# A uniform per-group rate for the one-hot pick units, and a later place in the loop for the edge matmul and its bias step

A Trainium2 kernel in Tile, reviewed for correctness before it was run.

## The reference

~~~python
import numpy as np
import jax
import jax.numpy as jnp
def _softmax(x, axis=-1):
    return jax.nn.softmax(x, axis=axis)
def _gelu(x):
    return jax.nn.gelu(x, approximate=True)
def _silu(x):
    return jax.nn.silu(x)
def _sigmoid(x):
    return jax.nn.sigmoid(x)
def _layernorm(x, axis=-1, eps=1e-05):
    m = jnp.mean(x, axis=axis, keepdims=True)
    v = jnp.var(x, axis=axis, keepdims=True)
    return (x - m) / jnp.sqrt(v + eps)
def _scatter_add(tgt, idx, src, axis=0):
    return tgt.at[idx].add(src)
def _segment_sum(src, seg, n):
    return jax.ops.segment_sum(src, seg, n)
kernel_name = 'mk_gnn_resnorm_d1_gnn_r8_220b8f'
def setup_inputs(seed: int=0):
    np.random.seed(seed)
    _w = jnp.asarray
    def _rec_inputs():
        import jax
        import jax.numpy as jnp
        _gk = jax.random.key(seed)
        x = -0.0005121 + 1.001 * jax.random.normal(jax.random.fold_in(_gk, 1), (6250, 64), jnp.float32)
        _s = jax.random.randint(jax.random.fold_in(_gk, 2), (100000,), 0, 6250, jnp.int32)
        _d = jax.random.randint(jax.random.fold_in(_gk, 3), (100000,), 0, 6250, jnp.int32)
        _loop = jnp.arange(6250, dtype=jnp.int32)
        src = jnp.concatenate([_s, _d, _loop])
        dst = jnp.concatenate([_d, _s, _loop])
        _o = jnp.argsort(dst, stable=True)
        src = src[_o]
        dst = dst[_o]
        edge_attr_64 = -8.16379e-05 + 0.999858 * jax.random.normal(jax.random.fold_in(_gk, 11), (206250, 64), jnp.float32)
        return (x, src, dst, edge_attr_64)
    x, src, dst, edge_attr_64 = _rec_inputs()
    def _L0_gnn_setup():
        import jax, jax.numpy as jnp
        import numpy as np
        N = 6250
        EG = 200000
        IN = 64
        OUT = 64
        H = 4
        D = OUT // H
        key = jax.random.key(seed)
        ks = jax.random.split(key, 12)
        s = 1.0 / np.sqrt(IN)
        return {'x': jax.random.normal(ks[0], (N, IN), jnp.float32), 'edge_attr': jax.random.normal(ks[1], (EG, IN), jnp.float32), 'edge_index': jax.random.randint(ks[2], (2, EG), 0, N, jnp.int32), 'Wq': jax.random.uniform(ks[3], (OUT, IN), jnp.float32, -s, s), 'bq': jax.random.uniform(ks[4], (OUT,), jnp.float32, -s, s), 'Wk': jax.random.uniform(ks[5], (OUT, IN), jnp.float32, -s, s), 'bk': jax.random.uniform(ks[6], (OUT,), jnp.float32, -s, s), 'We': jax.random.uniform(ks[7], (OUT, IN), jnp.float32, -s, s), 'be': jax.random.uniform(ks[8], (OUT,), jnp.float32, -s, s), 'Wv': jax.random.uniform(ks[9], (OUT, IN), jnp.float32, -s, s), 'bv': jax.random.uniform(ks[10], (OUT,), jnp.float32, -s, s)}
    _L0_gnn_all = _L0_gnn_setup()
    _L0_gnn_in = {k: v for k, v in _L0_gnn_all.items() if k in ('Wq', 'bq', 'Wk', 'bk', 'We', 'be', 'Wv', 'bv')}
    del _L0_gnn_all
    return {'x': x, 'src': src, 'dst': dst, 'edge_attr_64': edge_attr_64, 'L0_gnn_Wq': _L0_gnn_in['Wq'], 'L0_gnn_bq': _L0_gnn_in['bq'], 'L0_gnn_Wk': _L0_gnn_in['Wk'], 'L0_gnn_bk': _L0_gnn_in['bk'], 'L0_gnn_We': _L0_gnn_in['We'], 'L0_gnn_be': _L0_gnn_in['be'], 'L0_gnn_Wv': _L0_gnn_in['Wv'], 'L0_gnn_bv': _L0_gnn_in['bv']}
def reference(x, src, dst, edge_attr_64, L0_gnn_Wq, L0_gnn_bq, L0_gnn_Wk, L0_gnn_bk, L0_gnn_We, L0_gnn_be, L0_gnn_Wv, L0_gnn_bv):
    import jax
    import jax.numpy as jnp
    def _L0_gnn_ref(x, edge_attr, edge_index, Wq, bq, Wk, bk, We, be, Wv, bv):
        import jax, jax.numpy as jnp
        import numpy as np
        N = 6250
        EG = 200000
        IN = 64
        OUT = 64
        H = 4
        D = OUT // H
        n = x.shape[0]
        Qh = (x @ Wq.T + bq).reshape(n, H, D)
        Kh = (x @ Wk.T + bk).reshape(n, H, D)
        Vh = (x @ Wv.T + bv).reshape(n, H, D)
        Ee = (edge_attr @ We.T + be).reshape(-1, H, D)
        src = edge_index[0]
        dst = edge_index[1]
        score = (Kh[src] * Qh[dst] * (1.0 / np.sqrt(D)) * Ee).sum(-1)
        score = jnp.exp(jnp.clip(score, -5.0, 5.0))
        msg = Vh[src] * score[..., None]
        wV = jax.ops.segment_sum(msg, dst, num_segments=n)
        return wV.reshape(n, H * D)
    edge_index = jnp.stack([src, dst])
    x = _layernorm(x + _L0_gnn_ref(x, edge_attr_64, edge_index, L0_gnn_Wq, L0_gnn_bq, L0_gnn_Wk, L0_gnn_bk, L0_gnn_We, L0_gnn_be, L0_gnn_Wv, L0_gnn_bv), axis=-1)
    return x
_drawn_inputs = setup_inputs
def setup_inputs(seed=0):
    import zlib
    import numpy as np
    out = dict(_drawn_inputs(seed))
    spreads = {}
    factors = {'L0_gnn_bq': 2.919}
    for name, (base, spread) in spreads.items():
        noise = np.random.default_rng([zlib.crc32(name.encode()), seed]).standard_normal(out[name].shape)
        drawn = base * np.exp(spread * noise) if base else spread * noise
        out[name] = jnp.asarray(drawn.astype(out[name].dtype))
    for name, factor in factors.items():
        out[name] = (out[name] * factor).astype(out[name].dtype)
    return out
~~~

## The kernel before

This version passed the check below.

Parts that the change does not touch are left out, as marked.

~~~python
from contextlib import ExitStack
import concourse.bass as bass
import concourse.tile as tile
from concourse import mybir
from concourse._compat import with_exitstack
F32 = mybir.dt.float32
BF16 = mybir.dt.bfloat16
I32 = mybir.dt.int32
AF = mybir.ActivationFunctionType
OP = mybir.AluOpType
AX = mybir.AxisListType
P = 128
N = 6250
C = 64
H = 4
D = C // H
E = 206250
T = -(-E // P)
G = 8
NG = -(-T // G)
STEPS = [(g, 2) for g in range(0, NG - 8, 2)] + [(g, 1) for g in range(NG - 8, NG)]
NS = len(STEPS)
NR2 = 112
ONES = NS - 8
WHOLE = NS - 2
LG = 2
RG = 16
NB = 50
NR = P * NB
RING = 8
STEP = 31
SLACK = 27
BATCHES = 16, 32, 42, 47
KEYS = 26 * 8
W = 42
CB = 10
KVB = 5
TB = 4
PAD = N
SPARE = N + 1
TABLES = 4
BIG = N // P
REST = N - BIG * P
def tiles_of(g):
    return min(G, T - g * G)
def tiles_in(s):
    return sum(tiles_of(g) for g in groups_of(s))
def groups_of(s):
    return range(STEPS[s][0], STEPS[s][0] + STEPS[s][1])
BATCH = 4
UNITS = NB // 2
MOST = 5
LEAD = 6
XG = 5
def first_unit(g):
    return UNITS * ((g - LEAD) // 3) + (0, 9, 17)[(g - LEAD) % 3]
def when(k):
    return max(g for g in range(LEAD + 3 * k // UNITS + 3) if first_unit(g) <= k)
LAST = max(m for m in range(1, NG) if when(UNITS * m - 1) + 8 < NG)
BEGIN = [when(UNITS * m) for m in range(LAST)]
READY = [when(UNITS * m + UNITS - 1) for m in range(LAST)]
PICKED = [(READY[m] + 4, READY[m] + 5) for m in range(LAST)]
ALL_PICKED = {g for pair in PICKED for g in pair}
assert len(ALL_PICKED) == 2 * LAST and min(ALL_PICKED) > XG
assert all(BEGIN[m + 1] > BEGIN[m] + 1 for m in range(LAST - 1))
def place_of(g):
    s = max(s for s in range(NS) if STEPS[s][0] <= g)
    return s, (g - STEPS[s][0]) * G
def is_picked(g, j):
    return g in ALL_PICKED and j >= tiles_of(g) - 2
def about_where(g):
    return STEP * g + g // 32
def layer_norm(nc, pool, acc, p, b):
    mean = pool.tile([P, b], F32, name="mean")[:p]
    nc.vector.tensor_reduce(mean, acc, axis=AX.X, op=OP.add)
    nc.vector.tensor_scalar(mean, mean, 1.0 / C, None, op0=OP.mult)
    nc.vector.tensor_sub(acc, acc, mean[:, :, None].to_broadcast([p, b, C]))
    sq = pool.tile([P, b, C], F32, name="sq")[:p]
    nc.scalar.activation(sq, acc, AF.Square)
    var = pool.tile([P, b], F32, name="var")[:p]
    nc.vector.tensor_reduce(var, sq, axis=AX.X, op=OP.add)
    nc.vector.tensor_scalar(var, var, 1.0 / C, 1e-5, op0=OP.mult, op1=OP.add)
    nc.scalar.activation(var, var, AF.Sqrt)
    nc.vector.reciprocal(var, var)
    nc.vector.tensor_mul(acc, acc, var[:, :, None].to_broadcast([p, b, C]))
@with_exitstack
def tile_gnn(ctx: ExitStack, tc: tile.TileContext, x, by_rows, xT, wT, bias, beT, weT, eT, src, src_rows, dst,
             dst_rows, out):
    nc = tc.nc
    consts = ctx.enter_context(tc.tile_pool(name="consts", bufs=1))
    dram = ctx.enter_context(tc.tile_pool(name="dram", bufs=1, space=bass.MemoryType.DRAM))
    ctx.enter_context(tc.manual_schedule())
    kv_tab = dram.tile([NR, 2 * C], F32, name="kv_tab")
    q3_tab = dram.tile([NR, 3 * C], BF16, name="q3_tab")
    key_tab = dram.tile([NR2, 2 * G * P], BF16, name="key_tab")
    kv_v = kv_tab.rearrange("(p b) c -> p b c", p=P)
    q3_v = q3_tab.rearrange("(p b) (i c) -> p b i c", p=P, i=3)
    src_i = consts.tile([P, T], I32, name="src_i")
    dst_i = consts.tile([P, T], I32, name="dst_i")
    kvs = [consts.tile([P, 2 * G, 2 * C], F32, name=f"kv{i}") for i in range(KVB)]
    def kv_of(g):
        s = max(s for s in range(NS) if STEPS[s][0] <= g)
        j = (g - STEPS[s][0]) * G
        return kvs[s % KVB][:, j:j + G, :]
    diff = consts.tile([P, P], I32, name="diff")
    nc.gpsimd.iota(diff, pattern=[[1, P]], base=0, channel_multiplier=-1)
    row_i = consts.tile([P, 1], I32, name="row_i")
    nc.gpsimd.iota(row_i, pattern=[[0, 1]], base=0, channel_multiplier=1)
    ident = consts.tile([P, P], F32, name="ident")
    ident_b = consts.tile([P, P], BF16, name="ident_b")
    row = consts.tile([P, 1], F32, name="row")
    row3 = consts.tile([P, 1], F32, name="row3")
    from_row = consts.tile([P, 1], F32, name="from_row")
    upper = consts.tile([P, 1], F32, name="upper")
    half_b = consts.tile([P, 1], BF16, name="half_b")
    row_b = consts.tile([P, 1], BF16, name="row_b")
    minus_row3 = consts.tile([P, 1], F32, name="minus_row3")
    one_p = consts.tile([P, 1], F32, name="one_p")
    ones_b = consts.tile([3, P], BF16, name="ones_b")
    key = consts.tile([P, T, 2], BF16, name="key")
    key_i = consts.tile([P, KEYS], I32, name="key_i")
    base = consts.tile([2, NR2], I32, name="base")
    above = consts.tile([P, 7, 32], F32, name="above")
    below = consts.tile([P, 7, 32], F32, name="below")
    n_wide = consts.tile([1, 1], I32, name="n_wide")
    we_sb = consts.tile([P, 2 * C], F32, name="we_sb")
    be_p = consts.tile([3, G, C], BF16, name="be_p")
    wkv = consts.tile([P, 2, 2 * C], F32, name="wkv")
    w2 = consts.tile([P, 2 * C], F32, name="w2")
    bkv_p = consts.tile([3, BATCH, 2 * C], BF16, name="bkv_p")
    parts = consts.tile([P, NB // 2, 3, 2, C], BF16, name="parts")
    be_col = consts.tile([P, 1], F32, name="be_col")
    acc = consts.tile([P, RING, C], F32, name="acc")
    loads = ctx.enter_context(tc.tile_pool(name="loads", bufs=4))
    windows = ctx.enter_context(tc.tile_pool(name="windows", bufs=8))
    B = BIG + 1
    y = consts.tile([P, B, C], F32, name="y")
    y_flat = y.rearrange("p b c -> p (b c)")
    early = y_flat.bitcast(BF16)
    early_to = [early[:3 * W, k * G * P:(k + 1) * G * P].rearrange("p (j e) -> p j e", j=G) for k in range(4)]
    early_from = early[:, 4 * G * P:4 * G * P + BATCH * P]
    early_odd = y_flat[:, 2 * G * P + BATCH * P // 2:][:, :BATCH * P].bitcast(I32)
    ET, QW, at = {}, {}, {}
    SRC, FROM, ODD, KB, TO = ({} for _ in range(5))
    def fetch_edges(q):
        lo, hi = q * LG * G // 2, min((q + 1) * LG * G, T) // 2
        et = loads.tile([P, LG * G // 2, P], F32, name="et")
        nc.sync.dma_start(et[:, :hi - lo, :], eT[:, lo:hi, :])
        for g in range(q * LG, min((q + 1) * LG, NG)):
            ET[g] = et[:, (g % LG) * G // 2:(g % LG + 1) * G // 2, :]
    def fetch_queries(g):
# ... lines 152 to 158 left out
        QW[g] = windows.tile([3 * W, C], BF16, name="qw")
        nc.sync.dma_start(QW[g], q3_tab[bass.ds(at[g], W), :].rearrange("n (i c) -> (n i) c", i=3))
    def fetch_sources(m, pool):
        if m < LAST:
            SRC[m] = pool.tile([P, BATCH * P], I32, name="srcs")
# ... lines 164 to 169 left out
    def fetch_keys(g, pool):
        n = tiles_of(g) * P
        KB[g] = pool.tile([3 * W, G * P], BF16, name="kb", bufs=4)
# ... lines 173 to 188 left out
    def gather_kv(g, j):
        t = g * G + j
        return nc.gpsimd.indirect_dma_start(
            out=kv_of(g)[:, j, :], out_offset=None, in_=kv_tab[:, :],
            in_offset=bass.IndirectOffsetOnAxis(ap=src_i[:, t:t + 1], axis=0))
    def lots(s):
        some = []
        for g in groups_of(s):
            js = [j for j in range(tiles_of(g)) if not is_picked(g, j)]
            some += [(g, js[:len(js) // 2]), (g, js[len(js) // 2:])]
        return some
    def alone(some):
        return [(g, [j]) for g, js in some for j in js]
    def behind(ins, other):
        tc.add_manual_dep(ins.ins, other.ins.name, mybir.DependencyInfo(
# ... lines 204 to 210 left out
    with tc.tile_pool(name="nodes", bufs=1) as nodes, \
            tc.tile_pool(name="chunks", bufs=2) as chunks, \
            tc.tile_pool(name="npsum", bufs=4, space=bass.MemoryType.PSUM) as npsum:
        about_i = nodes.tile([NG // 2, 2], I32, name="about_i")
        nc.gpsimd.iota(about_i, pattern=[[STEP, 2]], base=0, channel_multiplier=2 * STEP)
        from_i = nodes.tile([P, 7, 32], I32, name="from_i")
        nc.gpsimd.iota(from_i, pattern=[[32 * STEP + 1, 7], [STEP, 32]], base=P - SLACK,
                       channel_multiplier=0)
        over_i = nodes.tile([P, 6], I32, name="over_i")
        nc.gpsimd.iota(over_i, pattern=[[-16, 6]], base=-16, channel_multiplier=1)
        three_i = nodes.tile([P, W], I32, name="three_i")
# ... lines 222 to 224 left out
        src_x = nodes.tile([P, XG * G], I32, name="src_x")
        nc.scalar.dma_start(src_x, src[:, :XG * G])
        w_sb = nodes.tile([C + 1, 3 * C], F32, name="w_sb")
# ... lines 228 to 230 left out
        tab = tables.enter_context(tc.tile_pool(name="tables", bufs=1))
        xT_sb = tab.tile([C + 1, NR], F32, name="xT_sb")
        ones = tab.tile([NB - CB, P], F32, name="ones")
        ones_tab = dram.tile([NB - CB, P], F32, name="ones_tab")
        rows_i = tab.tile([NR2, 2, G * P], I32, name="rows_i")
        key_rows = tab.tile([NR2, 2, G * P], BF16, name="key_rows")
# ... lines 237 to 249 left out
        bkv_all = nodes.tile([P, 2 * C], F32, name="bkv_all")
        nc.sync.dma_start(bkv_all, bias[:, :2 * C].to_broadcast([P, 2 * C]))
        bkv_sb = nodes.tile([3, 2 * C], F32, name="bkv_sb")
        nc.sync.dma_start(bkv_sb, bias[:, :2 * C].to_broadcast([3, 2 * C]))
        be_sb = nodes.tile([3, C], F32, name="be_sb")
# ... lines 255 to 260 left out
        XS = [x_rows[:, g * G:(g + 1) * G, :] for g in range(XG - 1)]
        XS.append(nodes.tile([P, G, C], F32, name="xs"))
        first_tiles = [(g, j) for g in range(XG) for j in range(G)]
        mark = []
        def collect(g, j):
            ins = nc.gpsimd.indirect_dma_start(
                out=XS[g][:, j, :], out_offset=None, in_=x[:, :],
                in_offset=bass.IndirectOffsetOnAxis(ap=src_x[:, g * G + j:g * G + j + 1], axis=0))
            if mark:
                behind(ins, mark[-1])
        for _ in range(G):
            collect(*first_tiles.pop(0))
        about = nodes.tile([NG // 2, 2], F32, name="about")
        over = nodes.tile([P, 6], F32, name="over")
        more32 = nodes.tile([P, 1], F32, name="more32")
        three = nodes.tile([P, W], F32, name="three")
# ... lines 277 to 280 left out
        def expected():
            nc.vector.tensor_copy(about, about_i)
            nc.vector.tensor_scalar(over, over_i, -0.5, None, op0=OP.is_gt)
            nc.vector.tensor_reduce(more32, over, axis=AX.X, op=OP.add)
            nc.vector.tensor_scalar(about, about, more32[:NG // 2], None, op0=OP.add)
        def thirds_of():
            nc.vector.tensor_scalar(three, three_i, -0.5, None, op0=OP.is_gt)
# ... lines 288 to 298 left out
        def three_parts(out_, values, n, times):
            part = nodes.tile([3, n], BF16, name="part", bufs=2)
            mask = nodes.tile([3, 1], F32, name="mask", bufs=2)
            cut = nodes.tile([3, n], F32, name="cut", bufs=2)
# ... lines 303 to 315 left out
        most = nodes.tile([NR2, 2], F32, name="most")
        least = nodes.tile([NR2, 2], F32, name="least")
        def destinations():
            turned = npsum.tile([2, NR2], F32, name="ps")
# ... lines 320 to 323 left out
            off = nodes.tile([NG // 2, 2], F32, name="off")
            nc.vector.tensor_sub(about, least[:NG // 2], about)
            nc.vector.tensor_scalar(off, about, SLACK + 0.5, None, op0=OP.is_gt)
            nc.vector.tensor_add(most[:NG // 2], most[:NG // 2], off)
            nc.vector.tensor_scalar(off, about, -SLACK - 0.5, None, op0=OP.is_lt)
            nc.vector.tensor_add(most[:NG // 2], most[:NG // 2], off)
            wide = nodes.tile([NR2, 1], F32, name="wide")
            nc.vector.tensor_reduce(wide, most, axis=AX.X, op=OP.add)
            one = nodes.tile([NR2, 1], F32, name="one")
            nc.vector.memset(one, 1.0)
            for i in range(2):
                nc.vector.tensor_scalar(key_rows[:, i], rows_i[:, i], least[:, i:i + 1], 3.0,
                                        op0=OP.subtract, op1=OP.mult)
            return wide, one
        def masks():
            nc.vector.tensor_scalar(from_i, from_i, P - 1, None, op0=OP.bitwise_and)
            from_f = nodes.tile([P, 7, 32], F32, name="from_f")
# ... lines 341 to 343 left out
        q3 = nodes.tile([P, NB, 3, C], BF16, name="q3")
# ... lines 345 to 349 left out
        for i in range(NB // CB):
            bs = slice(i * CB, (i + 1) * CB)
            kv_sb = chunks.tile([P, CB, 2 * C], F32, name="kv_sb")
            for b in range(0, CB, 2):
                two = slice(i * CB + b, i * CB + b + 2)
                ps = npsum.tile([P, 2, 3 * C], F32, name="ps")
                for u in range(2):
                    c0 = (i * CB + b + u) * P
                    mark.append(nc.tensor.matmul(ps[:, u, :], xT_sb[:, c0:c0 + P], w_sb, start=True,
                                                 stop=True))
                nc.scalar.activation(kv_sb[:, b:b + 2, :], ps[:, :, :2 * C], AF.Copy)
                q = ps[:, :, 2 * C:]
                nc.scalar.activation(q3[:, two, 0], q, AF.Copy)
                nc.vector.tensor_sub(q, q, q3[:, two, 0])
                late.append((q, two))
                if len(late) > 1:
                    rest_of_q()
# ... lines 367 to 410 left out
        pw = npsum.tile([1, 1], F32, name="ps")
# ... lines 412 to 415 left out
        late_pool = later.enter_context(tc.tile_pool(name="later", bufs=1))
# ... lines 417 to 427 left out
        def x_turned(g, h):
            tp = npsum.tile([P, 2, P], F32, name="tp", bufs=2)
# ... lines 430 to 433 left out
            xe = nodes.tile([P, 2, P], F32, name="xe", bufs=2)
            nc.scalar.activation(xe, tp, AF.Copy)
            return xe
        def first_kv(g, h, xe):
            pv = npsum.tile([P, 4, 2 * C], F32, name="pv", bufs=2)
            for u in range(2):
                nc.tensor.matmul(pv[:, 2 * u:2 * u + 2, :], xe[:, u, :], wkv, start=True, stop=True)
            return nc.vector.tensor_add(kv_of(g)[:, 4 * h:4 * h + 4, :], pv,
                                        bkv_all[:, None, :].to_broadcast([P, 4, 2 * C]))
        def parts_of_x(i, part):
# ... lines 444 to 488 left out
    with tc.If(rv == 0) as branch:
        with tc.tile_pool(name="work", bufs=2) as work, \
                tc.tile_pool(name="accp", bufs=1) as accp, \
                tc.tile_pool(name="fixed", bufs=1, space=bass.MemoryType.PSUM) as fixed, \
                tc.tile_pool(name="psum", bufs=1, space=bass.MemoryType.PSUM) as psum:
            OH, OF, EB, TERM, MSG, SCORE, HOT = ({} for _ in range(7))
            still = fixed.tile([P, 4 * P], F32, name="still")
# ... lines 496 to 500 left out
            room = fixed.tile([P, 4 * P], F32, name="room")
            pa = room[:, :3 * C]
            sum_ = room[:, 3 * C:4 * C]
            px = [fixed.tile([P, 4 * P], F32, name=f"pick{k}") for k in range(2)]
            xs = [accp.tile([P, 4 * P], F32, name=f"x{k}") for k in range(2)]
            ee = fixed.tile([P, G // 2, P], F32, name="ee")
            qq = fixed.tile([P, G // 2, P], F32, name="qq")
            qe = [fixed.tile([P, G, C], F32, name=f"qe{k}") for k in range(2)]
            def rooms_of(m):
                return px[m % 2].rearrange("p (j c) -> p j c", j=BATCH)
            def pairs(ap):
                return ap.rearrange("p (a b) -> p a b", b=2)
            def from_odd():
                return (work.tile([P, BATCH * P], BF16, name="from"),
                        work.tile([P, BATCH * P], I32, name="odd", bufs=3))
            def pieces(g):
                some, k, end = [], max(first_unit(g), 0), min(first_unit(g + 1), UNITS * LAST)
                while k < end:
                    some.append((k, min(end, k + MOST, (k // UNITS + 1) * UNITS)))
                    k = some[-1][1]
                return some
            def hots(k, end):
                m, lo, hi = k // UNITS, k % UNITS, (end - 1) % UNITS + 1
                HOT[k] = work.tile([P, MOST, BATCH * P], BF16, name="hot", bufs=5)
                shape = [P, hi - lo, BATCH * P // 2, 2]
# ... lines 526 to 529 left out
            def by_two(todo):
                blocks = [(k, w, w + 1 == end) for k, end in todo for w in range(k, end)]
                return [blocks[i:i + 2] for i in range(0, len(blocks), 2)]
            def picks(todo):
                for k, w, last in todo:
                    hot = HOT.pop(k) if last else HOT[k]
                    m, u = w // UNITS, w % UNITS
                    for part in range(3):
                        product(px[m % 2], parts[:, u, part].rearrange("p t c -> p (t c)"),
                                         hot[:, w - k, :], start=u == 0 and part == 0,
                                         stop=u == UNITS - 1 and part == 2)
            def picked(m):
                nc.vector.scalar_tensor_tensor(xs[m % 2], ODD.pop(m), upper, px[m % 2], op0=OP.is_equal,
# ... lines 543 to 549 left out
            def place_kv(m):
                for i, g in enumerate(PICKED[m]):
                    n = tiles_of(g)
                    nc.scalar.activation(kv_of(g)[:, n - 2:n, :], rooms_of(m)[:, 2 * i:2 * i + 2], AF.Copy)
            mark = []
            def product(*aps, **kw):
                mark.append(nc.tensor.matmul(*aps, **kw))
            def edges(g):
                n = tiles_of(g) // 2
                product(ee[:, :n, :], we_sb, ET[g][:, :n, :], start=True, stop=True)
            def biased(g):
                n = tiles_of(g) // 2
                EB[g] = work.tile([P, G // 2, P], F32, name="eb")
# ... lines 563 to 568 left out
            def terms(g):
                n = tiles_of(g) // 2
                TERM[g] = work.tile([P, G // 2, P], F32, name="term")
# ... lines 572 to 576 left out
            def onehot_edges(s):
                n, t0 = tiles_in(s), STEPS[s][0] * G
                if s <= ONES or (s - ONES) % 2 == 0:
                    OH[s] = work.tile([P, 2 * G, P], BF16, name="of")
# ... lines 581 to 587 left out
            def products(g):
                n = tiles_of(g)
                prod = work.tile([P, G, C], F32, name="prod", bufs=1)
                nc.vector.tensor_mul(prod[:, :n, :], kv_of(g)[:, :n, :C], qe[g % 2][:, :n, :])
                SCORE[g] = work.tile([P, G, H], F32, name="score", bufs=3)
# ... lines 593 to 599 left out
            def message(g):
                s, k = place_of(g)
                n = tiles_of(g)
                if s < WHOLE:
                    if k == 0:
                        MSG[s] = work.tile([P, 2 * G, 3, C], BF16, name="msg")
# ... lines 606 to 612 left out
            def part_of(g, i):
                s, k = place_of(g)
                n = tiles_of(g)
                return qe[g % 2][:, :n, :], MSG[s][:, k:k + n, i, :]
            def keep(g, i):
                left, part = part_of(g, i)
# ... lines 619 to 623 left out
                n = tiles_in(s)
                OF[s] = kvs[s % KVB][:, G:, :]
                nc.scalar.activation(OF[s][:, :n, :], OH[s][:, :n, :], AF.Copy)
            def pa_of(s):
                return {NS - 3: px[0][:, :3 * C], NS - 2: px[1][:, :C], NS - 1: ee[:, 0, :C]}.get(s, pa)
            def sums(s):
                n = tiles_in(s)
                for j in range(n):
                    product(pa_of(s), (OF if s >= WHOLE else OH)[s][:, j, :],
                            MSG[s][:, j].rearrange("p i c -> p (i c)") if s < WHOLE else MSG[s][:, j, :],
                            start=j == 0, stop=j == n - 1,
                                     skip_group_check=True)
            def mask_of(mask, s):
                g = STEPS[s][0]
                return mask[:, g // 32, g % 32:g % 32 + 1]
            def first_row(s):
                return about_where(STEPS[s][0]) - SLACK
            def add(s):
                b = first_row(s) // P
                what = pa_of(s)
                if s < WHOLE:
                    nc.vector.tensor_reduce(sum_, what.rearrange("p (i c) -> p c i", i=3), axis=AX.X,
                                            op=OP.add)
                    what = sum_
                for k, mask in ((b, above), (b + 1, below)):
                    if 0 <= k < BIG + 1:
                        slot = acc[:, k % RING]
                        nc.vector.scalar_tensor_tensor(slot, what, mask_of(mask, s), slot,
                                                       op0=OP.mult, op1=OP.add)
            stats = accp.tile([P, B, 2], F32, name="stats")
            rstd = accp.tile([P, B], F32, name="rstd")
            due = {b: min([s for s in range(NS) if first_row(s) >= (b + 1) * P] + [NS])
                   for b in range(B)}
            assert due[B - 3] <= NS - 4 and due[B - 2] < NS and first_row(NS - 1) // P == B - 1
            assert BATCHES[-1] == B - 2
            def close(b):
                slot = acc[:, b % RING]
                nc.vector.tensor_copy(y[:, b, :], slot)
                if b + RING < B:
                    n = P if b + RING < BIG else REST
                    nc.sync.dma_start(slot[:n], x[(b + RING) * P:(b + RING) * P + n, :])
            def spreads(b):
                six = work.tile([P, 6], F32, name="six")
                nc.vector.bn_stats(six, y[:, b, :])
                nc.vector.bn_aggr(stats[:, b, :], six)
            def roots(lo, hi):
                nc.vector.tensor_scalar(rstd[:, lo:hi], stats[:, lo:hi, 1], 1e-5, None, op0=OP.add)
                nc.scalar.activation(rstd[:, lo:hi], rstd[:, lo:hi], AF.Sqrt)
            def scales(lo, hi):
                nc.vector.reciprocal(rstd[:, lo:hi], rstd[:, lo:hi])
            def norm(b):
                nc.vector.tensor_scalar(y[:, b, :], y[:, b, :], stats[:, b, 0:1], rstd[:, b:b + 1],
                                        op0=OP.subtract, op1=OP.mult)
                n = P if b < BIG else REST
                nc.sync.dma_start(out[b * P:b * P + n, :], y[:n, b, :])
            def last_add(s):
                nc.vector.scalar_tensor_tensor(y[:, B - 1, :], pa_of(s), mask_of(above, s), y[:, B - 1, :],
                                               op0=OP.mult, op1=OP.add)
            closed, scaled, normed = 0, 0, 0
            step_of = {g: s for s in range(NS) for g in groups_of(s)}
            ends = {groups_of(s)[-1]: s for s in range(NS)}
            fetch_sources(1, work)
            for g in range(4, 6):
                fetch_keys(g, work)
            fetch_edges(2)
            for g in range(2):
                edges(g)
                biased(g)
                queries(g)
                terms(g)
            turn(0)
            edges(2)
            biased(2)
            for mc in pieces(0):
                hots(*mc)
            for g in range(NG + 1):
                now, before = g < NG, g > 0
                todo, ahead = pieces(g), pieces(g + 1)
                going, where = [], []
                if g < 2:
                    going = alone(lots(4)[2 * g:2 * g + 2])
                elif now and step_of[g] + KVB - 1 < NS:
                    going = lots(step_of[g] + KVB - 1)
                    going = alone(going[:2] if g == groups_of(step_of[g])[0] else going[2:])
                if g % LG == 0 and g + 3 * LG < NG:
                    fetch_edges(g // LG + 3)
                if g + 1 in BEGIN[1:]:
                    fetch_sources(BEGIN.index(g + 1) + 1, work)
                if g + 4 < NG:
                    fetch_queries(g + 4)
                if g + 6 < NG:
                    fetch_keys(g + 6, work)
                done = [s for s in range(NS) if groups_of(s)[-1] + 2 == g]
                parted = now and step_of[g] < WHOLE
                where.append(mark[-1])
                if g + 3 < NG:
                    edges(g + 3)
                if now:
                    products(g)
                    weigh(g)
                if g + 3 < NG:
                    biased(g + 3)
                for mc in ahead[:1]:
                    hots(*mc)
                if now:
                    message(g)
                if g + 4 < NG:
                    onehot_rows(g + 4, work.tile([3 * W, G, P], BF16, name="to", bufs=4))
                if parted:
                    keep(g, 0)
                for mc in ahead[1:]:
                    hots(*mc)
                if parted:
                    take(g, 0)
                if g > groups_of(ONES - 1)[-1]:
                    for s in done:
                        add(s)
                if g - 1 in READY:
                    picked(READY.index(g - 1))
                if g - 2 in READY:
                    picked_kv(READY.index(g - 2))
                    place_kv(READY.index(g - 2))
                where.append(mark[-1])
                for some in by_two(todo):
                    picks(some)
                    where.append(mark[-1])
                if g + 1 < NG:
                    turn(g + 1)
                if g + 2 < NG:
                    queries(g + 2)
                where.append(mark[-1])
                if g - 1 in ends and now:
                    sums(ends[g - 1])
                if g + 4 < NG:
                    onehot_rows_rest(g + 4)
                if parted:
                    keep(g, 1)
                if g in BEGIN:
                    sources(BEGIN.index(g) + 1, *from_odd())
                for i, lot in enumerate(going):
                    gather((lot, where[i * len(where) // len(going)]))
                for h in ([g] if g < NG - 3 else []) + ([g + 1] if NG - 4 <= g < NG - 1 else []):
                    if h not in ends:
                        continue
                    s = ends[h]
                    t0 = STEPS[s][0] * G
                    for t in range(t0, t0 + tiles_in(s)):
                        if t and t % KEYS == 0:
                            keys(t)
                    onehot_edges(s)
                    if s >= WHOLE:
                        widen(s)
                if parted:
                    take(g, 1)
                if g <= groups_of(ONES - 1)[-1]:
                    for s in done:
                        add(s)
                if g + 2 < NG:
                    terms(g + 2)
                if done:
                    while closed < B - 2 and due[closed] <= done[-1] + 1:
                        close(closed)
                        spreads(closed)
                        closed += 1
                    if closed in BATCHES and closed > scaled:
                        roots(scaled, closed)
                        scales(scaled, closed)
                        scaled = closed
                    for _ in range(3):
                        if normed < scaled:
                            norm(normed)
                            normed += 1
            sums(NS - 1)
            close(B - 2)
            spreads(B - 2)
            assert normed == B - 2
            roots(B - 2, B - 1)
            close(B - 1)
            last_add(NS - 1)
            spreads(B - 1)
            roots(B - 1, B)
            scales(B - 2, B - 1)
            norm(B - 2)
            scales(B - 1, B)
            norm(B - 1)
    with branch.Else():
        sums = [dram.tile([NR, C], F32, name=f"sums{i}") for i in range(TABLES)]
        with tc.tile_pool(name="gconsts", bufs=1) as gc, \
                tc.tile_pool(name="gloads", bufs=3) as loads, \
                tc.tile_pool(name="ggath", bufs=3) as gath, \
                tc.tile_pool(name="gwork", bufs=1) as work, \
                tc.tile_pool(name="gpsum", bufs=2, space=bass.MemoryType.PSUM) as psum:
            zeros = gc.tile([P, CB * C], F32, name="zeros")
            nc.vector.memset(zeros, 0.0)
            for s in sums:
                for i in range(0, NB, CB):
                    nc.scalar.dma_start(s.rearrange("(p n) c -> p (n c)", p=P)[:, i * C:(i + CB) * C],
                                        zeros)
            q_tab = dram.tile([NR, C], F32, name="q_tab")
            q_sb = gc.tile([P, NB, C], F32, name="q_sb")
            parts = gc.tile([P, NB, 3, C], BF16, name="parts")
            nc.sync.dma_start(parts, q3_v)
            nc.vector.tensor_add(q_sb, parts[:, :, 1], parts[:, :, 2])
            nc.vector.tensor_add(q_sb, q_sb, parts[:, :, 0])
            nc.sync.dma_start(q_tab.rearrange("(p b) c -> p b c", p=P), q_sb)
            upto = gc.tile([P, P], F32, name="upto")
            nc.vector.tensor_scalar(upto, diff, 0.0, None, op0=OP.is_le)
            spare = gc.tile([P, 1], F32, name="spare")
            nc.vector.tensor_scalar(spare, row, float(SPARE), None, op0=OP.add)
            dst_f = gc.tile([P, T], F32, name="dst_f")
            nc.vector.tensor_copy(dst_f, dst_i)
            dst_s = gc.tile([P, T], F32, name="dst_s")
            nc.vector.tensor_scalar(dst_s, dst_f, spare, None, op0=OP.subtract)
            ET, Q, AGG, IDX = {}, {}, {}, {}
            def load(g):
                n = tiles_of(g) // 2
                ET[g] = loads.tile([P, G // 2, P], F32, name="get")
                nc.sync.dma_start(ET[g][:, :n, :], eT[:, g * G // 2:g * G // 2 + n, :])
            def gather(g, j):
                if j == 0:
                    Q[g] = gath.tile([P, G, C], F32, name="gq")
                t = g * G + j
                if g >= 2 * 4 or is_picked(g, j):
                    gather_kv(g, j)
                nc.gpsimd.indirect_dma_start(
                    out=Q[g][:, j, :], out_offset=None, in_=q_tab[:, :],
                    in_offset=bass.IndirectOffsetOnAxis(ap=dst_i[:, t:t + 1], axis=0))
            def scatter(g, j):
                nc.gpsimd.indirect_dma_start(
                    out=sums[(g * G + j) % TABLES][:, :],
                    out_offset=bass.IndirectOffsetOnAxis(ap=IDX[g][:, j:j + 1], axis=0),
                    in_=AGG[g][:, j, :], in_offset=None, compute_op=OP.add)
            def compute(g):
                n = tiles_of(g)
                t0 = g * G
                same = work.tile([P, G, P], F32, name="same")
                count = work.tile([P, G], F32, name="count")
                for b in range(n // 4):
                    pb = psum.tile([P, 4, P], F32, name="gpb")
# ... lines 863 to 870 left out
                rows = work.tile([P, G], F32, name="rows")
                nc.vector.scalar_tensor_tensor(rows[:, :n], count[:, :n], 1.0, dst_s[:, t0:t0 + n],
                                               op0=OP.is_equal, op1=OP.mult)
                IDX[g] = work.tile([P, G], I32, name="idx", bufs=3)
                nc.vector.tensor_scalar(IDX[g][:, :n], rows[:, :n], spare, None, op0=OP.add)
                pe = psum.tile([P, G, C], F32, name="gpe")
                edge_values(pe, ET[g], n)
                prod = work.tile([P, G, C], F32, name="gprod")
                nc.vector.tensor_mul(prod[:, :n, :], kv_of(g)[:, :n, :C], Q[g][:, :n, :])
                nc.vector.tensor_mul(prod[:, :n, :], prod[:, :n, :], pe[:, :n, :])
                score = work.tile([P, G, H], F32, name="gscore")
# ... lines 882 to 887 left out
                AGG[g] = work.tile([P, G, C], F32, name="agg", bufs=2)
                msg = work.tile([P, G, C], F32, name="gmsg")
# ... lines 890 to 892 left out
                pa = psum.tile([P, G, C], F32, name="gpa")
# ... lines 894 to 896 left out
            for g in range(2):
                load(g)
                for j in range(tiles_of(g)):
                    gather(g, j)
            for g in range(NG + 1):
                if g + 2 < NG:
                    load(g + 2)
                if g < NG:
                    compute(g)
                for j in range(G):
                    if g + 2 < NG and j < tiles_of(g + 2):
                        gather(g + 2, j)
                    if g and j < tiles_of(g - 1):
                        scatter(g - 1, j)
        with tc.tile_pool(name="last", bufs=1) as last:
            B = BIG + 1
# ... lines 913 to 915 left out
            acc = last.tile([P, B, C], F32, name="gacc")
            nc.vector.memset(acc[:, BIG, :], 0.0)
            both(nc.sync.dma_start, acc, x)
            for i, s in enumerate(sums):
                part = last.tile([P, B, C], F32, name="part", bufs=2)
# ... lines 921 to 926 left out
def kernel(x, src, dst, edge_attr_64, L0_gnn_Wq, L0_gnn_bq, L0_gnn_Wk, L0_gnn_bk,
# ... lines 928 to 931 left out
    def padded(a, n, value=0):
        a = np.asarray(a)
        return np.concatenate([a, np.full((n - a.shape[0], *a.shape[1:]), value, a.dtype)])
    def whole(a):
        return np.ascontiguousarray(np.asarray(a))
    x = whole(x)
    edges = padded(edge_attr_64, P * T).reshape(T // 2, 2, P, C)
    arrays = {
        "in_x": x,
# ... lines 941 to 945 left out
        "in_weT": whole(np.asarray(L0_gnn_We).T),
        "in_eT": whole(edges.transpose(1, 3, 0, 2)).reshape(P, T // 2, P),
        "in_src": whole(padded(src, P * T).reshape(T, P).T),
        "in_src_rows": padded(src, P * T).reshape(T, P)[
# ... lines 950 to 955 left out
    args = [nc.dram_tensor(n, a.shape, mybir.dt.from_np(a.dtype), kind="ExternalInput").ap()
            for n, a in arrays.items()]
    args.append(nc.dram_tensor("out", (N, C), F32, kind="ExternalOutput").ap())
    with tile.TileContext(nc) as tc:
        tile_gnn(tc, *args)
    return run_bass_kernel_spmd(nc, [arrays], core_ids=[0]).results[0]["out"]
~~~

## The change

The pick units, which rebuild some source rows by one-hot matmuls in place of indirect gathers, are spread evenly at seven per group. They previously went out in a repeating nine, eight, eight pattern. The edge-value matmul of group `g + 3` moves behind the message work and the `picked` step, and its bias evacuation moves behind `keep(g, 1)`. Tensor and Vector work should be spread more evenly inside each trip, with the batch schedule still derived from `first_unit` through `when`.

~~~diff
--- before.py
+++ after.py
@@ -52,9 +52,9 @@
 MOST = 5
 LEAD = 6
 XG = 5
 def first_unit(g):
-    return UNITS * ((g - LEAD) // 3) + (0, 9, 17)[(g - LEAD) % 3]
+    return 7 * (g - LEAD)
 def when(k):
     return max(g for g in range(LEAD + 3 * k // UNITS + 3) if first_unit(g) <= k)
 LAST = max(m for m in range(1, NG) if when(UNITS * m - 1) + 8 < NG)
 BEGIN = [when(UNITS * m) for m in range(LAST)]
@@ -714,16 +714,11 @@
                 if g + 6 < NG:
                     fetch_keys(g + 6, work)
                 done = [s for s in range(NS) if groups_of(s)[-1] + 2 == g]
                 parted = now and step_of[g] < WHOLE
-                where.append(mark[-1])
-                if g + 3 < NG:
-                    edges(g + 3)
                 if now:
                     products(g)
                     weigh(g)
-                if g + 3 < NG:
-                    biased(g + 3)
                 for mc in ahead[:1]:
                     hots(*mc)
                 if now:
                     message(g)
@@ -739,8 +734,11 @@
                     for s in done:
                         add(s)
                 if g - 1 in READY:
                     picked(READY.index(g - 1))
+                where.append(mark[-1])
+                if g + 3 < NG:
+                    edges(g + 3)
                 if g - 2 in READY:
                     picked_kv(READY.index(g - 2))
                     place_kv(READY.index(g - 2))
                 where.append(mark[-1])
@@ -757,8 +755,10 @@
                 if g + 4 < NG:
                     onehot_rows_rest(g + 4)
                 if parted:
                     keep(g, 1)
+                if g + 3 < NG:
+                    biased(g + 3)
                 if g in BEGIN:
                     sources(BEGIN.index(g) + 1, *from_odd())
                 for i, lot in enumerate(going):
                     gather((lot, where[i * len(where) // len(going)]))
~~~

## The check

The check is the build for the chip, then a run in the instruction-level simulator with its race detector on. The run must end, and the outputs must be finite and agree with the reference within bounds. The ways it can end:

A. it passes
B. a data race: two accesses to the same memory (SBUF, PSUM or DRAM) that nothing orders, a PSUM bank conflict among them
C. a semaphore race: a wait that different increments can meet, or an increment or clear that is not ordered with a wait and can change what the wait sees
D. deadlock or hang: instructions wait on each other for ever, whether the build finds the cycle, the simulator stops, or the run times out
E. NaN or inf turns up in an output or on the way
F. wrong values: finite, but they differ from the reference by more than the check allows
G. a read of memory that was never written or still holds another tile's data, or an access out of bounds
H. the build refuses the kernel: no space, an operand or instruction that the hardware rules do not allow, or a check of the builder such as low-precision accumulation
I. the chip stops the program with an error

## The review, before the run

**Moved edge work.** `edges(g + 3)` writes the single PSUM tile `ee`, and `biased(g + 3)` evacuates it into `EB`. Both still happen once per trip in that order, before the next trip's `edges`.
- `EB` needs only g+2 and g+3 live when `terms(g + 2)` runs, so two slots suffice.
- `et` has four slots of two groups each. The slot taken at even g last held groups g-2 and g-1, whose matmuls are long issued.
- `ee` serves as the last step's sum only after `biased(201)` at g=198.
- `where` still gets a valid `mark[-1]` before the gathers, and each dependency points backwards.

**Hot tiles.** Seven units with `MOST = 5` make two pieces, or three when a batch boundary falls at offset 1 or 6 of a group. Offsets are 4m mod 7, so three-piece groups are never adjacent. At most 3+2 tiles are live against `bufs=5`, which is safe.

**Schedule arithmetic (least trusted).** `when(k)` searches only `range(LEAD + 3 * k // UNITS + 3)`. That bound assumes 25 units in three groups.
- With `return 7 * (g - LEAD)` the true group is 6 + k//7, which grows as 0.143k. The search stops at 8 + 3k//25, which grows as 0.12k.
- For `BEGIN` the two agree up to m=5. At m=6 the truth is 27 and `when` returns 26. At m=7 it is 31 against 29, and at m=8 it is 34 against 32.
- `READY` is early already at m=3: unit 99 belongs to group 20, but `when(99)` gives 19.
- The asserts do not notice. `BEGIN` still steps by at least 3, and `PICKED` is 13,14, 17,18, 20,21, 23,24 and so on, all distinct.
- `LAST` stays 62, although units 0..1549 at seven per group would need groups up to 227 and the loop ends at 202.

**Slots of `from`.** `from_odd` takes `work.tile([P, BATCH * P], BF16, name="from")` from a pool with `bufs=2`. `sources(m)` runs at `BEGIN[m-1]`, so `FROM[m+2]` is written at `BEGIN[m+1]` and needs the slot of `FROM[m]`. The body of `hots` is partly hidden, but it computes the batch m and must read `FROM[m]`. It runs one trip ahead through `pieces(g + 1)`.
- m=6: last unit 174 is in group 30, so its `hots` is in trip 29. `BEGIN[7]` is 29, and `hots` precedes `sources` in a trip. This just fits.
- m=7: last unit 199 is in group 34, so its `hots` is in trip 33. `BEGIN[8]` is 32, so trip 32 writes `FROM[9]` while `FROM[7]` and `FROM[8]` both have reads to come.

The kernel runs under `tc.manual_schedule()`, so code order holds. The write of `FROM[9]` waits for the release of `FROM[7]`, which depends on a `hots` standing behind that write. No third slot exists, so the cycle should be found at build.

**If the slots were no obstacle.** `picked(3)` runs in trip 20 before `picks` of units 98 and 99, so it reads an incomplete sum in `px[1]`. From m=5, `picked_kv` runs before that batch's last picks. By trip 202 only units below 1379 are issued, while late picks also write `px` banks lent to the final sums by `pa_of`. Values would be wrong. An accumulation-group check could also object to the open group.

**Other buffers.** `srcs` is read one trip after its load. `odd` has three slots and is freed by `picked`, which follows the same early schedule. The `kv` ring spacing is as before. Dtypes and shapes are untouched.

Chances: A 2%, B 3%, C 1%, D 66%, E 1%, F 16%, G 4%, H 6%, I 1%.

Forecast: D

## The result

The version deadlocked.

~~~text
DeadlockException: Deadlock detected!
Tile from_4082 (needed by I-4084, InstActivation from kernel.py::168) is waiting for a slot of tag 'from' (without tag= or offset=, a tile's tag is its name) of pool 'work' (bufs=2); all of that tag's slots are held by from_3533, from_3822.
Tile et_4302 (needed by I-4303, InstDMACopy from kernel.py::148) is waiting for a slot of tag 'et' (without tag= or offset=, a tile's tag is its name) of pool 'loads' (bufs=4); all of that tag's slots are held by et_3937, et_4123, et_604, et_606.
If the tiles on a line above must be live at the same time, raise bufs= for their tag or give some of them another tag.
  line 959, in kernel: with tile.TileContext(nc) as tc:
~~~

## The repair

A later version passed the same check. Against the failing version:

~~~diff
--- before.py
+++ after.py
@@ -49,19 +49,19 @@
     return range(STEPS[s][0], STEPS[s][0] + STEPS[s][1])
 BATCH = 4
 UNITS = NB // 2
 MOST = 5
 LEAD = 6
 XG = 5
 def first_unit(g):
     return 7 * (g - LEAD)
 def when(k):
-    return max(g for g in range(LEAD + 3 * k // UNITS + 3) if first_unit(g) <= k)
+    return LEAD + k // 7
 LAST = max(m for m in range(1, NG) if when(UNITS * m - 1) + 8 < NG)
 BEGIN = [when(UNITS * m) for m in range(LAST)]
 READY = [when(UNITS * m + UNITS - 1) for m in range(LAST)]
 PICKED = [(READY[m] + 4, READY[m] + 5) for m in range(LAST)]
 ALL_PICKED = {g for pair in PICKED for g in pair}
 assert len(ALL_PICKED) == 2 * LAST and min(ALL_PICKED) > XG
 assert all(BEGIN[m + 1] > BEGIN[m] + 1 for m in range(LAST - 1))
 def place_of(g):
     s = max(s for s in range(NS) if STEPS[s][0] <= g)
~~~

## Why

**The fault.** The change made `first_unit` linear, `return 7 * (g - LEAD)`, but left `when`, its inverse, with a search bound for the old rate:

`return max(g for g in range(LEAD + 3 * k // UNITS + 3) if first_unit(g) <= k)`

The bound lets `when(k)` reach at most 8 + 3k//25. The true group of unit k is now 6 + k//7, which grows faster (1/7 against 3/25 per unit). From some unit on the bound cuts the search short, so `BEGIN` and `READY` come too early. `BEGIN` is right up to m=5. Then it gives 26, 29, 32, 35 where the true groups are 27, 31, 34, 38. `pieces`, and so `hots` and `picks`, still follow the true rate.

**How the slots run out.** `from_odd` makes `from` in `work`, with two slots. `sources(m + 2)` is called in trip `BEGIN[m + 1]` and needs the slot of batch m. The last `hots` of batch m runs one trip before the group of unit 25m + 24.

- Batch 6: unit 174 is in group 30, so the last `hots` is in trip 29. `sources(8)` follows it in the same trip, which fits.
- Batch 7: unit 199 is in group 34, so the last `hots` is in trip 33. `sources(9)` is in trip 32.
- Batch 8: unit 224 is in group 38, so the last `hots` is in trip 37. `sources(10)` is in trip 35.

**Which trip stuck.** `et` tiles inside the loop are made only at the top of even trips. `from_4082` lies 145 numbers after `et_3937` and 41 before `et_4123`. An odd trip with its 21 pick matmuls, plus both trips' gathers and new tiles, exceeds 41 numbers, so the waiter is in the odd trip. The `et` spacing is about 93 numbers per trip, so the holders' gaps of 289 and 260 are about three trips each. That leaves 29, 35 or a later odd entry of `BEGIN`, and trip 29 fits its slot.

Trip 35 is the best reading. In code order `from_3533` (trip 29) and `from_3822` (trip 32) come first, then the write of `from_4082` (trip 35), then the last `hots` of batch 8 (trip 37). The write waits for a release that depends on that later `hots`.

The inversion at trip 32 probably passed. The late piece, units 196 to 199, is the first of trip 33 and stands ahead of `message(33)`. An engine other than Activation could reach it.

**The `et` line.** By the same count `et_4302` is the fetch of trip 38, and `et_3937` holds groups 40 and 41, whose `edges` come in trips 37 and 38. This wait most likely follows from the first.

**The repair.** `return LEAD + k // 7` is the exact inverse of `first_unit`. The last `hots` of batch m then falls in trip `READY[m] - 1`, and `sources(m + 2)` in `BEGIN[m + 1]`, which is at least `READY[m]`. Readers precede the write, with no slot added. It is a cure.

It also lowers `LAST` from 62 to 52, so the last unit, 1299, falls in group 191 of 202. With the short bound, `picked(3)` came in trip 20, ahead of the picks of units 98 and 99. That wrong order goes too.

The new places of `edges` and `biased` did not have to be undone. The passing version keeps them, and keeps seven units per group.

**Not settled.** The bodies of `hots`, `weigh` and `biased` are left out, so the instruction that closes the ring is not shown. Nor is it shown why `et_604` and `et_606` still hold slots.

## On a chip

The build refuses this version, so no program reaches a chip. If the same waits were emitted, the stuck Activation write would never be satisfied; the Trainium skill, "Debugging Trainium Hangs", lists unsatisfiable dependencies as a cause of kernel hangs. By the same arithmetic a third `from` slot would only put the inversion off to batch 12. However many slots there are, the code order has `picked(3)` reading an unfinished sum, hence wrong values; neither was run.

## The review in hindsight

The forecast was right. The deciding step was checking `when` as the inverse of the new `first_unit`: 6 + k//7 against 8 + 3k//25. The review then carried the early `BEGIN` into the two slots of `from`.

Two steps were weaker. "The kernel runs under `tc.manual_schedule()`, so code order holds" took an order inversion at trip 32 as enough for a cycle. Under `tc.manual_schedule()`, a slot wait holds up its own engine's queue. The late piece of trip 33 is `ahead[:1]`, ahead of `message(33)`, so it may still have been reachable. Counting tile numbers points to trip 35, where the last reader is two trips behind.

The line on `et` assumed a clean rotation of four slots. The tool shows `et_604` and `et_606` still holding two of them, though this did not decide the result.

## What to carry to other kernels

When a schedule function changes its rate, check every function that inverts it, search bounds included, at large arguments: a bound sized for the old rate may agree for the first few batches and drift afterwards. Compare the trip of each buffer's last reader with the trip that writes the tile taking its slot, for several batches and not only the first. Asserts on spacing and distinctness do not show that a derived schedule matches the real one.
